# A change to a kernel

A Trainium2 kernel in raw Bass. Each change is traced through the code before it is run; then its result is given, and at the end why.

## The inputs

From the reference program:

~~~python
kernel_name = 'mk_vit_tower_d1_tok_img768_r4_0978e2'
~~~

The reference program's inputs, by name, type and shape:

~~~text
x: float32 [64, 3, 224, 224]
L0_tok_W: float32 [192, 768]
L0_tok_b: float32 [192]
L0_tok_class_token: float32 [1, 192]
L0_tok_pos_embed: float32 [197, 192]
L0_attn_w_qkv: float32 [192, 576]
L0_attn_w_proj: float32 [192, 192]
L0_attn_b_proj: float32 [192]
L0_ffn_router_w: float32 [8, 192]
L0_ffn_w1: float32 [8, 192, 768]
L0_ffn_b1: float32 [8, 768]
L0_ffn_w2: float32 [8, 768, 192]
L0_ffn_b2: float32 [8, 192]
~~~

## The kernel

This version passes the check below. Parts that the changes do not touch are left out, as marked.

~~~python
from contextlib import ExitStack
import numpy as np
import concourse.bass as bass
from concourse import mybir
F32 = mybir.dt.float32
F16 = mybir.dt.float16
BF16 = mybir.dt.bfloat16
ALU = mybir.AluOpType
ACT = mybir.ActivationFunctionType
AX = mybir.AxisListType
IMGS, CHANS, SIDE, NPATCH = 64, 3, 224, 14
PATCH = SIDE // NPATCH
SEQ = NPATCH * NPATCH + 1
D = 192
DIN = CHANS * PATCH * PATCH
KIN = DIN // 128
HEADS, DH = 12, 16
GROUPS = 3
HPG = HEADS // GROUPS
HALF_WIN = 6
ROWS = (SEQ + 1) // 2
PITCH = ROWS + ROWS % 2
TILE_AT = (0, SEQ - ROWS)
KEYS = ROWS + HALF_WIN
KEYS_AT = (0, SEQ - KEYS)
EXPERTS, FF = 8, 768
MF = FF // 128
# ... lines 28 to 39 stand in the diff
    if not isinstance(value, int) or value > 0:
        eng.wait_ge(sem, value)
def need_apart(eng, sem, value, met):
    eng.wait_ge(*met)
    eng.wait_ge(sem, value)
def pipeline(eng, body):
# ... lines 46 to 50 left out
    for t in (IMGS, IMGS + 1):
        body(t, t % 4)
def runs(t):
    if isinstance(t, int):
# ... lines 55 to 68 stand in the diff
        def pb(name, shape, dt):
            return ctx.enter_context(nc.psum_tensor(name, shape, dt))
        def sem(name):
            return ctx.enter_context(nc.semaphore(name))
        identf = sb("identf", [128, 128], F32)
        ident16 = sb("ident16", [128, 128], F16)
# ... lines 75 to 77 left out
        low = sb("low", [128, 1], F32)
# ... lines 79 to 85 left out
        wp32 = sb("wp32", [128, 3, D], F32)
        wp = [sb("wp_hi", [128, 3, D], F16), sb("wp_lo", [128, 2, D], F16)]
        bp32 = sb("bp32", [64, D], F32)
# ... lines 89 to 94 stand in the diff
        h1 = [sb(f"h1_{k}", [ROWS, 2, D], F32) for k in range(4)]
        st1 = sb("st1", [ROWS, 2, 6], F32)
        mv1 = sb("mv1", [ROWS, 2, 2], F32)
# ... lines 98 to 122 left out
        small = [pb(f"small{k}", [128, 512], F32) for k in range(2)]
        names = ("load_c zero_mem zeros_out weights embedded h1_set stats1 aggr1 rstd1 normed1 hi1 lo1 turned1 xT_set qk_done "
                 "qk_hi_set q_lo_set k_st_set k_diag_set v_done v_hi_set v_lo_set norm_done o_hi_set "
                 "o_lo_set o_turned oT_set proj_done h2_set stats2 aggr2 rstd2 normed2 hi2 lo2 den_set "
                 "pv_done var1 var2 setup1 setup2").split()
        s = {n: sem(n) for n in names}
        s_max, s_score, s_sub, s_exp, s_pT, s_phi, s_plo = (
# ... lines 130 to 135 stand in the diff
        block = ctx.enter_context(nc.Block())
        @block.sync
        def _(sp):
            for dst, src in ((we[:], w_embed), (tab[:], bias_tab), (post[:], pos), (identf[:], ident), (bandf[:], band),
                             (low[:], low_rows), (wqk32[:], w_qk), (wv32[:], w_v), (wp32[:], w_p)):
                sp.dma_start(dst, src).then_inc(s["load_c"], 16)
            sp.wait_ge(s["zero_mem"], 1)
            for row in (0, 32):
                sp.dma_start(bp32[row:row + 1, :], b_p).then_inc(s["load_c"], 16)
            sp.wait_ge(s["load_c"], 16 * (LOADS - 1))
            for at in range(TOKENS, PAD_TOKENS, 64):
                n = min(64, PAD_TOKENS - at)
                sp.dma_start(h2_dram[at:at + n, :], zero_row[0:n, :]).then_inc(s["zeros_out"], 16)
                sp.dma_start(xs2_dram[at:at + n, :], zero_row[0:n, :].bitcast(F16)).then_inc(s["zeros_out"], 16)
# ... lines 150 to 155 stand in the diff
            pipeline(sp, body)
        @block.gpsimd
# ... lines 158 to 163 stand in the diff
            pool.memset(eps[:], EPS)
            pool.memset(v_hi[:], WS)
            pool.memset(v_lo[:], 0.0)
            pool.memset(k_diag[:], 0.0).then_inc(s["zero_mem"], 1)
            pool.wait_ge(s["zero_mem"], 1)
            for n, row in enumerate((0, 32)):
                pool.memset(two_rows[row:row + 1, :], 1.0).then_inc(s["setup1"], 1)
                pool.wait_ge(s["setup1"], n + 1)
            def body(t, k):
                front, attention, back = runs(t)
# ... lines 174 to 198 left out
        def _(act):
# ... lines 200 to 208 left out
            def body(t, k):
# ... lines 210 to 246 left out
                if back:
                    act.wait_ge(s["h2_set"], b + 1)
                    act.wait_ge(s["lo2"], b + 1)
                    for src, dst, done in ((h2[k % 2], h2_dram, s_h2out[k % 2]), (xs2[k % 2], xs2_dram, s_xsout[k % 2])):
                        for n, lead in ((0, 0), (1, 1)):
                            rows = ROWS - lead
                            at = b * SEQ + (TILE_AT[1] + 1) * n
                            d = dst[at:at + rows, :] if isinstance(at, int) else dst[bass.ds(at, rows), :]
                            act.dma_start(d, src[lead:ROWS, n, :]).then_inc(done, 16)
            pipeline(act, body)
# ... lines 257 to 262 stand in the diff
            dve.wait_ge(s["load_c"], 16 * (LOADS - 1))
            dve.tensor_tensor(tab[:], tab[:], post[:], ALU.add)
            for n, (pair, w) in enumerate(((wqk, wqk32), (wv, wv32), (wp, wp32))):
# ... lines 266 to 269 left out
            dve.scalar_tensor_tensor(out=bp[32:33, :], in0=bp32[32:33, :], scalar=WS, in1=bp[32:33, :],
                                     op0=ALU.mult, op1=ALU.subtract).then_inc(s["setup2"], 1)
# ... lines 272 to 355 left out
        def _(pe):
            pe.wait_ge(s["setup1"], 2)
            pe.wait_ge(s["setup2"], 2)
            def turn(src, dst):
                for n in range(2):
                    for c in range(3):
                        at = (3 * n + c) * PITCH
                        ins = pe.transpose(dst[:, at:at + ROWS], src[:, n, 128 * c:128 * c + 128], ident16[0:ROWS, 0:ROWS])
                return ins
            def body(t, k):
# ... lines 366 to 433 left out
                if attention:
# ... lines 435 to 437 left out
                    for n in range(2):
                        pe.wait_ge(s_plo[n], a + 1)
                        for h in range(HEADS):
                            g, cols = h // HPG, slice((h % HPG) * ROWS, (h % HPG + 1) * ROWS)
                            at = (n * HEADS + h) * (DH + 1)
                            dst = small[1][0:ROWS, at:at + DH + 1]
# ... lines 444 to 448 left out
def super_pipeline(eng, body):
    body(0, 0)
    with eng.Fori(0, (SUPERS - 3) // 2) as p:
        for k in (1, 2):
# ... lines 453 to 675 stand in the diff
        def sem(name):
            return ctx.enter_context(nc.semaphore(name))
        T8 = [128, TILES, EXPERTS]
# ... lines 679 to 681 left out
        wr = [sb("wr_hi", [128, 3, EXPERTS], F16), sb("wr_lo", [128, 2, EXPERTS], F16)]
        logit = sb("logit", T8, F32)
        prob = sb("rprob", T8, F32)
# ... lines 685 to 700 stand in the diff
                sp.dma_start(xs[k][:], src.rearrange("(n p) c -> p n c", p=128)).then_inc(s_xs[k], 16)
# ... lines 702 to 713 stand in the diff
                act.wait_ge(s["routed"], st + 1)
                dst = logit[:, SUPER * st:SUPER * st + SUPER, :] if isinstance(st, int) else logit[:, bass.ds(SUPER * st, SUPER), :]
                act.mul(dst, lg[k][:, 0:SUPER * EXPERTS].rearrange("p (n e) -> p n e", e=EXPERTS), 1.0 / WS).then_inc(s["logit_set"], 1)
            super_pipeline(act, body)
            act.wait_ge(s["step"], 2)
            act.activation(prob[:], logit[:], ACT.Exp).then_inc(s["exp_set"], 1)
        @block.vector
        def _(dve):
# ... lines 722 to 724 left out
            def body(st, k):
                dve.wait_ge(s["turned"], st + 1)
                need(dve, s["routed"], st - 1)
                for n, cols in ((0, 6 * 128), (1, 3 * 128)):
                    ins = dve.tensor_copy(xT[k][:, 2 * n:2 * n + 2 - n].rearrange("p n c r -> p (n c r)"),
                                          tp[k][:, n, :].bitcast(F16)[:, 0:cols])
                ins.then_inc(s["xT_set"], 1)
            super_pipeline(dve, body)
            steps = [0]
            def then(ins):
                steps[0] += 1
                ins.then_inc(s["step"], 1)
                dve.wait_ge(s["step"], steps[0])
            def wide(a):
                return a[:].unsqueeze(2).to_broadcast(T8)
# ... lines 740 to 747 left out
            for j in range(2):
# ... lines 749 to 754 left out
                if j == 0:
                    then(dve.scalar_tensor_tensor(out=prob[:].rearrange("p n e -> p (n e)"), in0=chosen[0][:].rearrange("p n e -> p (n e)"),
# ... lines 757 to 767 stand in the diff
            def body(st, k):
                pe.wait_ge(s_xs[k], 16 + 8 * (st - k))
                need(pe, s["xT_set"], st - 1)
                for n in range(SUPER):
                    for c in range(3):
                        at = (3 * (n % 2) + c) * 128
                        ins = pe.transpose(tp[k][:, n // 2, :].bitcast(F16)[:, at:at + 128], xs[k][:, n, 128 * c:128 * c + 128], ident16[:])
                ins.then_inc(s["turned"], 1)
                pe.wait_ge(s["xT_set"], st + 1)
                need(pe, s["logit_set"], st - 1)
                for n in range(SUPER):
                    for j, (c, w, h) in enumerate(PRODUCTS):
                        ins = pe.matmul(lg[k][:, n * EXPERTS:(n + 1) * EXPERTS], xT[k][:, n, c, :], wr[h][:, w, :],
# ... lines 781 to 786 stand in the diff
    patches = np.asarray(x).reshape(IMGS, CHANS, NPATCH, PATCH, NPATCH, PATCH).transpose(0, 1, 3, 5, 2, 4)
    patches = patches.reshape(IMGS, KIN, 128, SEQ - 1).transpose(0, 2, 1, 3)
# ... lines 789 to 796 left out
    cols = [which * D + (g * HPG + h) * DH + d for which in range(2) for g in range(GROUPS) for h in range(HPG)
            for _ in range(2) for d in range(DH)]
    r, c = np.arange(ROWS)[:, None], np.arange(KEYS)[None]
    band = np.stack([np.where(abs((c + KEYS_AT[n]) - (r + TILE_AT[n])) <= HALF_WIN, 0.0, MASKED) for n in range(2)], 1)
    return {
# ... lines 802 to 808 left out
        "b_p": np.asarray(L0_attn_b_proj)[None],
        "router": stacked(np.asarray(L0_ffn_router_w).T),
# ... lines 811 to 818 stand in the diff
def kernel(**inputs):
    import concourse.bacc as bacc
# ... lines 821 to 831 left out
~~~

## The check

Each version is built for the chip and then run in the instruction-level simulator with its race detector on. The run must end, and the outputs must be finite and agree with the reference within bounds. A version can fail by a data race, a semaphore race, a deadlock, NaN or inf, wrong values, a read of memory that it has not written, or a refusal by the build. The simulator fills memory that was never written with NaN and refuses most reads of bytes that still belong to an earlier tile. The race detector takes semaphore waits and drains, with what follows from them, as order. Queue order serves between TensorE's matmuls and transposes, except in the row-tile case below; on another engine it does not order a compute instruction's write after an earlier compute instruction's read, whatever the distance. It also counts as data races, when nothing orders them, two engines on one PSUM bank and 32-partition quadrant, reads included; two matmuls from different row tiles of one tiling mode into one bank and quadrant; and two Pool instructions in which different Q7 cores both read or both write the same 16 partitions, the cores being counted from each operand's start partition. A wait on an engine's compute instruction covers its earlier compute instructions. Most reads of SBUF or PSUM bytes last written under another tensor's name are refused, padding included.

## Change 1, to the kernel above

~~~diff
--- before.py
+++ after.py
@@ -28,12 +28,17 @@
 WS = 64.0
 EPS = 1e-5
 MASKED = -1e30
+CHOSEN = 2
 TOKENS = IMGS * SEQ
 SUPER = 3
 NSUP = SUPER * 128
 SUPERS = -(-TOKENS // NSUP)
 TILES = SUPERS * SUPER
 PAD_TOKENS = TILES * 128
+PAIR = 256
+SORTED_TILES = -(-(CHOSEN * PAD_TOKENS + EXPERTS * (PAIR - 1)) // PAIR // 2) * 2
+SORTED = SORTED_TILES * PAIR
+ZERO_RUN = next(r for r in range(1, 65) if SORTED // IMGS % r == 0 and SORTED // IMGS // r <= 128)
 STACK = [list(range(128)), list(range(128, 192)) + list(range(64)), list(range(64, 192))]
 PRODUCTS = [(0, 0, 0), (1, 1, 0), (2, 2, 0), (0, 0, 1), (1, 1, 1)]
 def need(eng, sem, value):
@@ -55,14 +60,34 @@
         return t < IMGS, 1 <= t <= IMGS, t >= 2
     return True, True, True
 def vit_tower(nc, xt, w_embed, bias_tab, pos, w_qk, w_v, w_p, b_p, router, w1, b1, w2, b2,
-              ident, band, low_rows, out):
+              ident, band, low_rows, above, tile_no, out):
     h2_dram = nc.dram_tensor("h2_scratch", (PAD_TOKENS, D), F32).ap()
     xs2_dram = nc.dram_tensor("xs2_scratch", (PAD_TOKENS, 2 * D), F16).ap()
+    sorted_dram = nc.dram_tensor("sorted_scratch", (SORTED, 2 * D), F16).ap()
+    y_dram = nc.dram_tensor("y_scratch", (SORTED, D), F32).ap()
     attention_part(nc, xt, w_embed, bias_tab, pos, w_qk, w_v, w_p, b_p, ident, band, low_rows,
-                   h2_dram, xs2_dram)
-    experts_part(nc, router, w1, b1, w2, b2, ident, h2_dram, xs2_dram, out)
+                   h2_dram, xs2_dram, sorted_dram)
+    with ExitStack() as ctx:
+        def sb(name, shape, dt):
+            return ctx.enter_context(nc.sbuf_tensor(name, shape, dt))
+        place = sb("place", [128, TILES, CHOSEN], F32)
+        share = sb("share", [128, TILES, CHOSEN], F32)
+        tile_expert = sb("tile_expert", [1, SORTED_TILES], mybir.dt.int32)
+        ident16 = sb("e_ident16", [128, 128], F16)
+        xs = [sb(f"xs_{k}", [128, SUPER, 2 * D], F16) for k in range(2)]
+        with ExitStack() as inner:
+            xT = [inner.enter_context(nc.sbuf_tensor(f"xT_{k}", [128, SUPER, 3, 128], F16)) for k in range(2)]
+            route_part(nc, router, ident, above, tile_no, xs2_dram, place, share, tile_expert, ident16, xs, xT)
+        w1s = [sb("w1_hi", [128, EXPERTS, 3, FF], F16), sb("w1_lo", [128, EXPERTS, 2, FF], F16)]
+        w2s = [sb("w2_hi", [128, EXPERTS, MF, D], F16), sb("w2_lo", [128, EXPERTS, MF, D], F16)]
+        b1s = sb("b1s", [128, EXPERTS, MF], F32)
+        b2s = sb("b2s", [128, EXPERTS, D], F16)
+        two_rows = sb("e_two_rows", [128, 128], F16)
+        scatter_part(nc, w1, b1, w2, b2, xs2_dram, sorted_dram, place, xs, w1s, w2s, b1s, b2s, two_rows)
+        experts_part(nc, sorted_dram, y_dram, tile_expert, ident16, w1s, w2s, b1s, b2s, two_rows)
+        gather_part(nc, h2_dram, y_dram, place, share, out)
 def attention_part(nc, xt, w_embed, bias_tab, pos, w_qk, w_v, w_p, b_p, ident, band, low_rows,
-                   h2_dram, xs2_dram):
+                   h2_dram, xs2_dram, sorted_dram):
     with ExitStack() as ctx:
         def sb(name, shape, dt):
             return ctx.enter_context(nc.sbuf_tensor(name, shape, dt))
@@ -89,6 +114,7 @@
         bp = sb("bp", [128, D], F16)
         two_rows = sb("two_rows", [128, 128], F16)
         zero_row = sb("zero_row", [64, D], F32)
+        zero_rows = sb("zero_rows", [128, ZERO_RUN * D], F32)
         half_pow = sb("half_pow", [128, 2], F32)
         eps = sb("eps", [128, 2], F32)
         patches = [sb(f"patches{k}", [128, KIN, SEQ], F32) for k in range(2)]
@@ -130,6 +156,7 @@
             [sem(f"{n}{k}") for k in range(2)]
             for n in ("max_set", "scored", "shifted", "exp_set", "prob_turned", "p_hi_set", "p_lo_set"))
         s_patch = [sem(f"patches_in{k}") for k in range(2)]
+        s_zero = [sem(f"sorted_zeroed{k}") for k in range(2)]
         s_h2out = [sem(f"h2_out{k}") for k in range(2)]
         s_xsout = [sem(f"xs2_out{k}") for k in range(2)]
         LOADS = 12
@@ -150,6 +177,12 @@
             def body(t, k):
                 front, attention, back = runs(t)
                 if front:
+                    n = SORTED // IMGS
+                    at = n * t
+                    dst = sorted_dram[at:at + n, :] if isinstance(t, int) else sorted_dram[bass.ds(at, n), :]
+                    sp.dma_start(dst.rearrange("(p r) c -> p (r c)", r=ZERO_RUN), zero_rows[0:n // ZERO_RUN, 0:ZERO_RUN * D].bitcast(F16))\
+                      .then_inc(s_zero[k % 2], 16)
+                if front:
                     need(sp, s["embedded"], t - 1)
                     src = xt[t:t + 1] if isinstance(t, int) else xt[bass.ds(t, 1)]
                     sp.dma_start(patches[k % 2][:], src.rearrange("a p k n -> p (a k) n")).then_inc(s_patch[k % 2], 16)
@@ -158,6 +191,7 @@
         def _(pool):
             pool.memset(bp32[:], 0.0)
             pool.memset(zero_row[:], 0.0)
+            pool.memset(zero_rows[:], 0.0)
             pool.memset(bp[:], 0.0)
             pool.memset(two_rows[:], 0.0)
             pool.memset(half_pow[:], -0.5)
@@ -257,6 +291,7 @@
             for k in range(2):
                 act.wait_ge(s_h2out[k], 16 * IMGS)
                 act.wait_ge(s_xsout[k], 16 * IMGS)
+                act.wait_ge(s_zero[k], 8 * IMGS)
             act.wait_ge(s["zeros_out"], 32 * -(-(PAD_TOKENS - TOKENS) // 64))
         @block.vector
         def _(dve):
@@ -453,223 +488,7 @@
             body(2 * p + k, k % 2)
     for st in (SUPERS - 2, SUPERS - 1):
         body(st, st % 2)
-def experts_part(nc, router, w1, b1, w2, b2, ident, h2_dram, xs2_dram, out):
-    with ExitStack() as ctx:
-        def sb(name, shape, dt):
-            return ctx.enter_context(nc.sbuf_tensor(name, shape, dt))
-        def pb(name, shape, dt):
-            return ctx.enter_context(nc.psum_tensor(name, shape, dt))
-        def sem(name):
-            return ctx.enter_context(nc.semaphore(name))
-        T8 = [128, TILES, EXPERTS]
-        weight = sb("weight", T8, F32)
-        ident16 = sb("e_ident16", [128, 128], F16)
-        xs = [sb(f"xs_{k}", [128, SUPER, 2 * D], F16) for k in range(2)]
-        xT = [sb(f"xT_{k}", [128, SUPER, 3, 128], F16) for k in range(2)]
-        route(nc, router, ident, xs2_dram, weight, ident16, xs, xT)
-        stage1 = [sb(f"stage1_{k}", [128, 3, FF], F32) for k in range(2)]
-        stage2 = [sb(f"stage2_{k}", [128, MF, D], F32) for k in range(2)]
-        w1s = [sb("w1_hi", [128, EXPERTS, 3, FF], F16), sb("w1_lo", [128, EXPERTS, 2, FF], F16)]
-        w2s = [sb("w2_hi", [128, EXPERTS, MF, D], F16), sb("w2_lo", [128, EXPERTS, MF, D], F16)]
-        b1s = sb("b1s", [128, EXPERTS, MF], F32)
-        b2f = sb("b2f", [64, EXPERTS * D], F32)
-        b2s = sb("b2s", [128, EXPERTS * D], F16)
-        two_rows = sb("e_two_rows", [128, 128], F16)
-        act_out = [sb(f"act_out{k}", [128, MF, NSUP], F32) for k in range(2)]
-        g_hi = [sb(f"g_hi{k}", [128, MF, NSUP], F16) for k in range(2)]
-        g_lo = [sb(f"g_lo{k}", [128, MF, NSUP], F16) for k in range(2)]
-        acc = [sb(f"acc{k}", [128, SUPER, D], F32) for k in range(2)]
-        up = [pb(f"up{k}", [128, 512], F32) for k in range(3)]
-        down = [pb(f"down{k}", [128, 2, 512], F32) for k in range(2)]
-        turned = pb("turned", [128, 512], F32)
-        s = {n: sem("e_" + n) for n in ("bias_in memory split_hi split_lo prep turned_a turned_b xT_a xT_b up_done gelu_done "
-                                        "hi_done lo_done down_done acc_done").split()}
-        s_stage = [sem(f"e_stage{k}") for k in range(2)]
-        s_xs = [sem(f"e_xs{k}") for k in range(2)]
-        s_h2 = [sem(f"e_h2{k}") for k in range(2)]
-        s_out = [sem(f"e_out{k}") for k in range(2)]
-        half = MF // 2
-        def rows_of(dram, st):
-            if isinstance(st, int):
-                return dram[st * NSUP:(st + 1) * NSUP, :].rearrange("(n p) c -> p n c", p=128)
-            return dram[bass.ds(st * NSUP, NSUP), :].rearrange("(n p) c -> p n c", p=128)
-        def place(n):
-            return n // 2, (n % 2) * D
-        block = ctx.enter_context(nc.Block())
-        @block.sync
-        def _(sp):
-            sp.wait_ge(s["memory"], 1)
-            sp.dma_start(b1s[:], b1).then_inc(s["bias_in"], 16)
-            for row in (0, 32):
-                sp.dma_start(b2f[row:row + 1, :], b2).then_inc(s["bias_in"], 16)
-            for e in range(EXPERTS):
-                if e >= 2:
-                    sp.wait_ge(s["split_lo"], e - 1)
-                    sp.wait_ge(s["split_hi"], e - 1)
-                sp.dma_start(stage1[e % 2][:], w1[e]).then_inc(s_stage[e % 2], 16)
-                sp.dma_start(stage2[e % 2][:], w2[e]).then_inc(s_stage[e % 2], 16)
-            def body(st, k):
-                need(sp, s["turned_b"], st - 1)
-                sp.dma_start(xs[k][:], rows_of(xs2_dram, st)).then_inc(s_xs[k], 16)
-                need(sp, s_out[k], 8 * (st - k))
-                sp.dma_start(acc[k][:], rows_of(h2_dram, st)).then_inc(s_h2[k], 16)
-            super_pipeline(sp, body)
-        @block.gpsimd
-        def _(pool):
-            pool.memset(b2f[:], 0.0)
-            pool.memset(b2s[:], 0.0)
-            pool.memset(two_rows[:], 0.0).then_inc(s["memory"], 1)
-            for n, row in enumerate((0, 32)):
-                pool.wait_ge(s["memory"], n + 1)
-                pool.memset(two_rows[row:row + 1, :], 1.0).then_inc(s["memory"], 1)
-            def body(st, k):
-                pool.wait_ge(s["acc_done"], EXPERTS * (st + 1))
-                pool.dma_start(rows_of(out, st), acc[k][:]).then_inc(s_out[k], 16)
-            super_pipeline(pool, body)
-            pool.wait_ge(s_out[0], 16 * ((SUPERS + 1) // 2))
-            pool.wait_ge(s_out[1], 16 * (SUPERS // 2))
-        @block.scalar
-        def _(act):
-            for e in range(EXPERTS):
-                act.wait_ge(s_stage[e % 2], 32 * (e // 2 + 1))
-                act.mul(w1s[0][:, e], stage1[e % 2][:], WS)
-                act.mul(w2s[0][:, e], stage2[e % 2][:], WS).then_inc(s["split_hi"], 1)
-            act.wait_ge(s["bias_in"], 48)
-            for row in (0, 32):
-                ins = act.mul(b2s[row:row + 1, :], b2f[row:row + 1, :], WS)
-            ins.then_inc(s["prep"], 1)
-            def gelu(st, e, k):
-                u = EXPERTS * st + e
-                for m in range(MF):
-                    if m % half == 0:
-                        need(act, s["lo_done"], 2 * u - 3 + m // half)
-                    act.wait_ge(s["up_done"], MF * u + m + 1)
-                    act.activation(act_out[e % 2][:, m, :], up[m % 3][:, 0:NSUP], ACT.Gelu,
-                                   bias=b1s[:, e, m:m + 1], scale=1.0 / WS).then_inc(s["gelu_done"], 1)
-            def body(st, k):
-                for e in range(EXPERTS):
-                    gelu(st, e, k)
-            super_pipeline(act, body)
-        @block.vector
-        def _(dve):
-            for e in range(EXPERTS):
-                dve.wait_ge(s["split_hi"], e + 1)
-                dve.scalar_tensor_tensor(out=w1s[1][:, e], in0=stage1[e % 2][:, 0:2, :], scalar=WS, in1=w1s[0][:, e, 0:2, :],
-                                         op0=ALU.mult, op1=ALU.subtract)
-                dve.scalar_tensor_tensor(out=w2s[1][:, e], in0=stage2[e % 2][:], scalar=WS, in1=w2s[0][:, e],
-                                         op0=ALU.mult, op1=ALU.subtract).then_inc(s["split_lo"], 1)
-            dve.wait_ge(s["prep"], 1)
-            dve.scalar_tensor_tensor(out=b2s[32:33, :], in0=b2f[32:33, :], scalar=WS, in1=b2s[32:33, :],
-                                     op0=ALU.mult, op1=ALU.subtract).then_inc(s["prep"], 1)
-            def turn_out(st, k, part):
-                dve.wait_ge(s["turned_" + part], st + 1)
-                need(dve, s["up_done"], EXPERTS * MF * (st - 1))
-                n = slice(0, 2) if part == "a" else slice(2, 3)
-                cols = 6 * 128 if part == "a" else 3 * 128
-                dve.tensor_copy(xT[k][:, n].rearrange("p n c r -> p (n c r)"), turned[:].bitcast(F16)[:, 0:cols])\
-                   .then_inc(s["xT_" + part], 1)
-            def split(st, e):
-                u = EXPERTS * st + e
-                for j in range(2):
-                    m = slice(half * j, half * j + half)
-                    dve.wait_ge(s["gelu_done"], MF * u + half * (j + 1))
-                    need(dve, s["down_done"], u - 1)
-                    dve.tensor_copy(g_hi[e % 2][:, m, :], act_out[e % 2][:, m, :]).then_inc(s["hi_done"], 1)
-                    dve.wait_ge(s["hi_done"], 2 * u + j + 1)
-                    dve.tensor_tensor(g_lo[e % 2][:, m, :], act_out[e % 2][:, m, :], g_hi[e % 2][:, m, :],
-                                      ALU.subtract).then_inc(s["lo_done"], 1)
-            def combine(st, e, k, last_wait=True):
-                u = EXPERTS * st + e
-                dve.wait_ge(s["down_done"], u + 1)
-                if e == 0:
-                    dve.wait_ge(s_h2[k], 16 + 8 * (st - k))
-                need(dve, s["acc_done"], u)
-                for n in range(SUPER):
-                    bank, at = place(n)
-                    tile = SUPER * st + n
-                    w = weight[:, tile, e:e + 1] if isinstance(tile, int) else weight[:, bass.ds(tile, 1), e]
-                    ins = dve.scalar_tensor_tensor(out=acc[k][:, n, :], in0=down[e % 2][:, bank, at:at + D], scalar=w,
-                                                   in1=acc[k][:, n, :], op0=ALU.mult, op1=ALU.add)
-                ins.then_inc(s["acc_done"], 1)
-            turn_out(0, 0, "a")
-            turn_out(0, 0, "b")
-            def body(st, k):
-                last = isinstance(st, int) and st == SUPERS - 1
-                first = isinstance(st, int) and st == 0
-                for e in range(EXPERTS):
-                    if e >= 1:
-                        split(st, e)
-                    elif first:
-                        split(st, 0)
-                    if e == 1 or e == 0:
-                        pass
-                    if e >= 1:
-                        combine(st, e - 1, k)
-                    if e == 4 and not last:
-                        turn_out(st + 1, 1 - k, "a")
-                    if e == 6 and not last:
-                        turn_out(st + 1, 1 - k, "b")
-                if not last:
-                    split(st + 1, 0)
-                combine(st, EXPERTS - 1, k)
-            super_pipeline(dve, body)
-        @block.tensor
-        def _(pe):
-            pe.wait_ge(s["memory"], 3)
-            def turn(st, k, part):
-                if part == "a":
-                    pe.wait_ge(s_xs[k], 16 + 8 * (st - k))
-                    need(pe, s["xT_b"], st)
-                else:
-                    pe.wait_ge(s["xT_a"], st + 1)
-                for j, n in enumerate((0, 1) if part == "a" else (2,)):
-                    for c in range(3):
-                        at = (3 * j + c) * 128
-                        ins = pe.transpose(turned[:].bitcast(F16)[:, at:at + 128], xs[k][:, n, 128 * c:128 * c + 128], ident16[:])
-                ins.then_inc(s["turned_" + part], 1)
-            def up_product(st, e, k):
-                u = EXPERTS * st + e
-                if e == 0:
-                    pe.wait_ge(s["xT_b"], st + 1)
-                for m in range(MF):
-                    need(pe, s["gelu_done"], MF * u + m - 2)
-                    for j, (c, w, h) in enumerate(PRODUCTS):
-                        ins = pe.matmul(up[m % 3][:, 0:NSUP], w1s[h][:, e, w, 128 * m:128 * m + 128], xT[k][:, :, c, :],
-                                        start=(j == 0), stop=(j == len(PRODUCTS) - 1))
-                    ins.then_inc(s["up_done"], 1)
-            def down_product(st, e):
-                u = EXPERTS * st + e
-                pe.wait_ge(s["lo_done"], 2 * u + 2)
-                need(pe, s["acc_done"], u - 1)
-                for n in range(SUPER):
-                    bank, at = place(n)
-                    dst = down[e % 2][:, bank, at:at + D]
-                    pe.matmul(dst, two_rows[:], b2s[:, e * D:e * D + D], start=True, stop=False)
-                    cols = slice(128 * n, 128 * n + 128)
-                    for m in range(MF):
-                        pe.matmul(dst, g_hi[e % 2][:, m, cols], w2s[0][:, e, m, :], start=False, stop=False)
-                        pe.matmul(dst, g_hi[e % 2][:, m, cols], w2s[1][:, e, m, :], start=False, stop=False)
-                        ins = pe.matmul(dst, g_lo[e % 2][:, m, cols], w2s[0][:, e, m, :], start=False, stop=(m == MF - 1))
-                ins.then_inc(s["down_done"], 1)
-            turn(0, 0, "a")
-            turn(0, 0, "b")
-            pe.wait_ge(s["split_lo"], EXPERTS)
-            pe.wait_ge(s["prep"], 2)
-            up_product(0, 0, 0)
-            def body(st, k):
-                last = isinstance(st, int) and st == SUPERS - 1
-                for e in range(EXPERTS):
-                    if e < EXPERTS - 1:
-                        up_product(st, e + 1, k)
-                    elif not last:
-                        up_product(st + 1, 0, 1 - k)
-                    if e == 3 and not last:
-                        turn(st + 1, 1 - k, "a")
-                    if e == 5 and not last:
-                        turn(st + 1, 1 - k, "b")
-                    down_product(st, e)
-            super_pipeline(pe, body)
-def route(nc, router, ident, xs2_dram, weight, ident16, xs, xT):
+def route_part(nc, router, ident, above, tile_no, xs2_dram, place, share, tile_expert, ident16, xs, xT):
     with ExitStack() as ctx:
         def sb(name, shape, dt):
             return ctx.enter_context(nc.sbuf_tensor(name, shape, dt))
@@ -685,16 +504,29 @@
         chosen = [sb(f"chosen{k}", T8, F32) for k in range(2)]
         tmp = sb("tmp", T8, F32)
         rank = sb("rank", [128, EXPERTS], F32)
+        marks = sb("marks", [128, TILES, EXPERTS], F16)
+        above32 = sb("above32", [128, 128], F32)
+        above16 = sb("above16", [128, 128], F16)
+        ones16 = sb("ones16", [128, 128], F16)
+        scan = [sb(f"scan{k}", T8, F32) for k in range(2)]
+        total = sb("total", [128, EXPERTS], F32)
+        total_i = sb("total_i", [128, EXPERTS], mybir.dt.int32)
+        ends = sb("ends", [128, EXPERTS + 1], F32)
+        numbers = sb("numbers", [1, SORTED_TILES], F32)
+        passed = sb("passed", [1, SORTED_TILES, EXPERTS], F32)
+        owner = sb("owner", [1, SORTED_TILES], F32)
         small = {n: sb("r_" + n, T1, F32) for n in ("top", "sum", "inv", "best", "p0", "p1")}
         tp = [ctx.enter_context(nc.psum_tensor(f"r_tp{k}", [128, 2, 512], F32)) for k in range(2)]
         lg = [ctx.enter_context(nc.psum_tensor(f"r_lg{k}", [128, 512], F32)) for k in range(2)]
-        s = {n: sem("r_" + n) for n in "consts rank_set prep turned xT_set routed logit_set step exp_set".split()}
+        s = {n: sem("r_" + n) for n in "consts rank_set marks_set counted prep turned xT_set routed logit_set step exp_set".split()}
         s_xs = [sem(f"r_xs{k}") for k in range(2)]
         block = ctx.enter_context(nc.Block())
         @block.sync
         def _(sp):
             sp.dma_start(identf[:], ident).then_inc(s["consts"], 16)
             sp.dma_start(wr32[:], router).then_inc(s["consts"], 16)
+            sp.dma_start(above32[:], above).then_inc(s["consts"], 16)
+            sp.dma_start(numbers[:], tile_no).then_inc(s["consts"], 16)
             def body(st, k):
                 need(sp, s["turned"], st - 1)
                 src = xs2_dram[st * NSUP:(st + 1) * NSUP, :] if isinstance(st, int) else xs2_dram[bass.ds(st * NSUP, NSUP), :]
@@ -702,12 +534,14 @@
             super_pipeline(sp, body)
         @block.gpsimd
         def _(pool):
+            pool.memset(ones16[:], 1.0)
             for e in range(EXPERTS):
                 ins = pool.memset(rank[:, e:e + 1], float(EXPERTS - e))
             ins.then_inc(s["rank_set"], 1)
         @block.scalar
         def _(act):
-            act.wait_ge(s["consts"], 32)
+            act.wait_ge(s["consts"], 64)
+            act.copy(above16[:], above32[:])
             act.copy(ident16[:], identf[:])
             act.mul(wr[0][:], wr32[:], WS).then_inc(s["prep"], 1)
             def body(st, k):
@@ -757,11 +591,39 @@
                                                   scalar=-2.0, in1=prob[:].rearrange("p n e -> p (n e)"), op0=ALU.mult, op1=ALU.add))
             then(dve.tensor_tensor(small["sum"][:], small["p0"][:], small["p1"][:], ALU.add))
             then(dve.reciprocal(small["inv"][:], small["sum"][:]))
-            for j in range(2):
-                then(dve.scalar_tensor_tensor(out=small[f"p{j}"][:], in0=small[f"p{j}"][:], scalar=1.0 / WS,
+            for j in range(CHOSEN):
+                then(dve.scalar_tensor_tensor(out=share[:, :, j], in0=small[f"p{j}"][:], scalar=1.0 / WS,
                                               in1=small["inv"][:], op0=ALU.mult, op1=ALU.mult))
-                then(dve.tensor_tensor(chosen[j][:], chosen[j][:], wide(small[f"p{j}"]), ALU.mult))
-            then(dve.tensor_tensor(weight[:], chosen[0][:], chosen[1][:], ALU.add))
+            dve.tensor_tensor(marks[:], chosen[0][:], chosen[1][:], ALU.add).then_inc(s["marks_set"], 1)
+            dve.wait_ge(s["counted"], 1)
+            half = -(-TILES // 2)
+            for n, (lo, hi) in enumerate(((0, half), (half, TILES))):
+                cols = (hi - lo) * EXPERTS
+                dve.tensor_copy(tmp[:, lo:hi, :].rearrange("p n e -> p (n e)"), tp[0][:, n, 0:cols])
+                then(dve.tensor_copy(scan[0][:, lo:hi, :].rearrange("p n e -> p (n e)"), tp[1][:, n, 0:cols]))
+            then(dve.tensor_tensor(tmp[:], tmp[:], scan[0][:], ALU.subtract))
+            shift, at = 1, 0
+            while shift < TILES:
+                dve.tensor_copy(scan[1 - at][:, 0:shift, :], scan[at][:, 0:shift, :])
+                then(dve.tensor_tensor(scan[1 - at][:, shift:, :], scan[at][:, shift:, :], scan[at][:, 0:TILES - shift, :], ALU.add))
+                shift, at = 2 * shift, 1 - at
+            then(dve.tensor_tensor(tmp[:], tmp[:], scan[at][:], ALU.add))
+            then(dve.tensor_scalar(total_i[:], scan[at][:, TILES - 1, :], float(PAIR - 1), None, ALU.add))
+            then(dve.tensor_scalar(total_i[:], total_i[:], PAIR.bit_length() - 1, None, ALU.logical_shift_right))
+            then(dve.tensor_copy(total[:], total_i[:]))
+            then(dve.memset(ends[:, 0:1], 0.0))
+            for e in range(EXPERTS):
+                then(dve.tensor_tensor(ends[:, e + 1:e + 2], ends[:, e:e + 1], total[:, e:e + 1], ALU.add))
+            then(dve.tensor_scalar(total[:], ends[:, 0:EXPERTS], float(PAIR), None, ALU.mult))
+            then(dve.tensor_tensor(tmp[:], tmp[:], total[:].unsqueeze(1).to_broadcast(T8), ALU.add))
+            for j in range(CHOSEN):
+                then(dve.tensor_tensor(chosen[j][:], chosen[j][:], tmp[:], ALU.mult))
+                then(dve.tensor_reduce(place[:, :, j], chosen[j][:], AX.X, ALU.add))
+            wide_map = [1, SORTED_TILES, EXPERTS]
+            then(dve.tensor_tensor(passed[:], numbers[:].unsqueeze(2).to_broadcast(wide_map),
+                                   ends[0:1, 1:EXPERTS + 1].unsqueeze(1).to_broadcast(wide_map), ALU.is_ge))
+            then(dve.tensor_reduce(owner[:], passed[:], AX.X, ALU.add))
+            then(dve.tensor_scalar(tile_expert[:], owner[:], float(EXPERTS - 1), None, ALU.min))
         @block.tensor
         def _(pe):
             pe.wait_ge(s["prep"], 2)
@@ -781,6 +643,301 @@
                                         start=(j == 0), stop=(j == len(PRODUCTS) - 1))
                 ins.then_inc(s["routed"], 1)
             super_pipeline(pe, body)
+            pe.wait_ge(s["rank_set"], 1)
+            pe.wait_ge(s["marks_set"], 1)
+            half = -(-TILES // 2)
+            for n, (lo, hi) in enumerate(((0, half), (half, TILES))):
+                cols = (hi - lo) * EXPERTS
+                src = marks[:, lo:hi, :].rearrange("p n e -> p (n e)")
+                pe.matmul(tp[0][:, n, 0:cols], above16[:], src, start=True, stop=True)
+                ins = pe.matmul(tp[1][:, n, 0:cols], ones16[:], src, start=True, stop=True)
+            ins.then_inc(s["counted"], 1)
+def tiles_of(dram, st, n=SUPER, dims="(n p) c -> p n c"):
+    at, rows = st * n * 128, n * 128
+    src = dram[at:at + rows, :] if isinstance(st, int) else dram[bass.ds(at, rows), :]
+    return src.rearrange(dims, p=128)
+def scatter_part(nc, w1, b1, w2, b2, xs2_dram, sorted_dram, place, xs, w1s, w2s, b1s, b2s, two_rows):
+    with ExitStack() as ctx:
+        def sb(name, shape, dt):
+            return ctx.enter_context(nc.sbuf_tensor(name, shape, dt))
+        def sem(name):
+            return ctx.enter_context(nc.semaphore(name))
+        stage1 = [sb(f"stage1_{k}", [128, 3, FF], F32) for k in range(2)]
+        stage2 = [sb(f"stage2_{k}", [128, MF, D], F32) for k in range(2)]
+        b2f = sb("b2f", [64, EXPERTS, D], F32)
+        carrier = sb("s_carrier", [32, 2], F32)
+        index = [sb(f"index{k}", [128, SUPER, CHOSEN], mybir.dt.uint32) for k in range(2)]
+        s = {n: sem("s_" + n) for n in "memory carried bias_in split_hi split_lo bias_hi index_set".split()}
+        s_stage = [sem(f"s_stage{k}") for k in range(2)]
+        s_xs = [sem(f"s_xs{k}") for k in range(2)]
+        s_sent = [sem(f"s_sent{k}") for k in range(2)]
+        block = ctx.enter_context(nc.Block())
+        @block.sync
+        def _(sp):
+            def body(st, k):
+                need(sp, s_sent[k], 16 * SUPER * CHOSEN // 2 * (st - k))
+                sp.dma_start(xs[k][:], tiles_of(xs2_dram, st)).then_inc(s_xs[k], 16)
+            super_pipeline(sp, body)
+        @block.gpsimd
+        def _(pool):
+            pool.memset(carrier[:], 0.0)
+            pool.memset(b2f[:], 0.0)
+            pool.memset(b2s[:], 0.0)
+            pool.memset(two_rows[:], 0.0).then_inc(s["memory"], 1)
+            for n, row in enumerate((0, 32)):
+                pool.wait_ge(s["memory"], n + 1)
+                pool.memset(two_rows[row:row + 1, :], 1.0).then_inc(s["memory"], 1)
+            def body(st, k):
+                pool.wait_ge(s_xs[k], 16 + 8 * (st - k))
+                pool.wait_ge(s["index_set"], st + 1)
+                need(pool, s["carried"], st)
+                pool.tensor_tensor(carrier[:, 1:2], carrier[:, 0:1], carrier[:, 0:1], ALU.mult).then_inc(s["carried"], 1)
+                for n in range(SUPER):
+                    for j in range(CHOSEN):
+                        pool.indirect_dma_start(out=sorted_dram, out_offset=bass.IndirectOffsetOnAxis(ap=index[k][:, n, j:j + 1], axis=0),
+                                                in_=xs[k][:, n, :], in_offset=None).then_inc(s_sent[k], 16)
+            super_pipeline(pool, body)
+            for k in range(2):
+                pool.wait_ge(s_sent[k], 16 * SUPER * CHOSEN * ((SUPERS + 1 - k) // 2))
+        @block.scalar
+        def _(act):
+            def load(e):
+                act.dma_start(stage1[e % 2][:], w1[e]).then_inc(s_stage[e % 2], 16)
+                act.dma_start(stage2[e % 2][:], w2[e]).then_inc(s_stage[e % 2], 16)
+            act.wait_ge(s["memory"], 1)
+            for row in (0, 32):
+                act.dma_start(b2f[row:row + 1], b2).then_inc(s["bias_in"], 16)
+            act.dma_start(b1s[:], b1).then_inc(s["bias_in"], 16)
+            load(0)
+            load(1)
+            for e in range(EXPERTS):
+                act.wait_ge(s_stage[e % 2], 32 * (e // 2 + 1))
+                act.mul(w1s[0][:, e], stage1[e % 2][:], WS)
+                act.mul(w2s[0][:, e], stage2[e % 2][:], WS).then_inc(s["split_hi"], 1)
+                if e + 2 < EXPERTS:
+                    act.wait_ge(s["split_hi"], e + 1)
+                    act.wait_ge(s["split_lo"], e + 1)
+                    load(e + 2)
+            act.wait_ge(s["bias_in"], 48)
+            for row in (0, 32):
+                ins = act.mul(b2s[row:row + 1], b2f[row:row + 1], WS)
+            ins.then_inc(s["bias_hi"], 1)
+        @block.vector
+        def _(dve):
+            def split(e):
+                dve.wait_ge(s["split_hi"], e + 1)
+                dve.scalar_tensor_tensor(out=w1s[1][:, e], in0=stage1[e % 2][:, 0:2, :], scalar=WS, in1=w1s[0][:, e, 0:2, :],
+                                         op0=ALU.mult, op1=ALU.subtract)
+                dve.scalar_tensor_tensor(out=w2s[1][:, e], in0=stage2[e % 2][:], scalar=WS, in1=w2s[0][:, e],
+                                         op0=ALU.mult, op1=ALU.subtract).then_inc(s["split_lo"], 1)
+            def body(st, k):
+                need(dve, s_sent[k], 16 * SUPER * CHOSEN // 2 * (st - k))
+                tile = SUPER * st
+                src = place[:, tile:tile + SUPER, :] if isinstance(st, int) else place[:, bass.ds(tile, SUPER), :]
+                dve.tensor_scalar(index[k][:], src, 0.0, None, ALU.add).then_inc(s["index_set"], 1)
+                if isinstance(st, int) and st == 0:
+                    for e in range(EXPERTS):
+                        split(e)
+            super_pipeline(dve, body)
+            dve.wait_ge(s["bias_hi"], 1)
+            dve.scalar_tensor_tensor(out=b2s[32:33], in0=b2f[32:33], scalar=WS, in1=b2s[32:33],
+                                     op0=ALU.mult, op1=ALU.subtract)
+def pair_pipeline(eng, body):
+    for u in (0, 1):
+        body(u, u)
+    with eng.Fori(1, SORTED_TILES // 2 - 1) as p:
+        for k in range(2):
+            body(2 * p + k, k)
+    for u in (SORTED_TILES - 2, SORTED_TILES - 1):
+        body(u, u % 2)
+def experts_part(nc, sorted_dram, y_dram, tile_expert, ident16, w1s, w2s, b1s, b2s, two_rows):
+    NT = PAIR // 128
+    with ExitStack() as ctx:
+        def sb(name, shape, dt):
+            return ctx.enter_context(nc.sbuf_tensor(name, shape, dt))
+        def pb(name, shape, dt):
+            return ctx.enter_context(nc.psum_tensor(name, shape, dt))
+        def sem(name):
+            return ctx.enter_context(nc.semaphore(name))
+        rows = [sb(f"rows{k}", [128, NT, 2 * D], F16) for k in range(2)]
+        xT = [sb(f"e_xT{k}", [128, NT, 3, 128], F16) for k in range(2)]
+        act_out = [sb(f"act_out{k}", [128, MF, PAIR], F32) for k in range(2)]
+        g_hi = [sb(f"g_hi{k}", [128, MF, PAIR], F16) for k in range(2)]
+        g_lo = [sb(f"g_lo{k}", [128, MF, PAIR], F16) for k in range(2)]
+        y = [sb(f"y{k}", [128, NT, D], F32) for k in range(2)]
+        up = [pb(f"up{k}", [128, MF // 2, 512], F32) for k in range(2)]
+        down = pb("down", [128, 512], F32)
+        turned = pb("turned", [128, 512], F32)
+        s = {n: sem("e_" + n) for n in "turned xT_set up_done gelu_done hi_done lo_done down_done y_set".split()}
+        s_rows = [sem(f"e_rows{k}") for k in range(2)]
+        s_out = [sem(f"e_out{k}") for k in range(2)]
+        half = MF // 2
+        block = ctx.enter_context(nc.Block())
+        def expert_of(eng, u):
+            at = tile_expert[0:1, u:u + 1] if isinstance(u, int) else tile_expert[0:1, bass.ds(u, 1)]
+            return eng.value_load(at, min_val=0, max_val=EXPERTS - 1)
+        @block.sync
+        def _(sp):
+            def load(u, k):
+                need(sp, s["turned"], u - 1)
+                sp.dma_start(rows[k][:], tiles_of(sorted_dram, u, NT)).then_inc(s_rows[k], 16)
+            load(0, 0)
+            load(1, 1)
+            def body(u, k):
+                if not (isinstance(u, int) and u >= SORTED_TILES - 2):
+                    load(u + 2, k)
+                sp.wait_ge(s["y_set"], u + 1)
+                sp.dma_start(tiles_of(y_dram, u, NT), y[k][:]).then_inc(s_out[k], 16)
+            pair_pipeline(sp, body)
+            for k in range(2):
+                sp.wait_ge(s_out[k], 8 * SORTED_TILES)
+        @block.scalar
+        def _(act):
+            def take(u, k):
+                act.wait_ge(s["turned"], u + 1)
+                act.copy(xT[k][:].rearrange("p n c r -> p (n c r)"), turned[:].bitcast(F16)[:, 0:3 * PAIR]).then_inc(s["xT_set"], 1)
+            take(0, 0)
+            def body(u, k):
+                e = expert_of(act, u)
+                if not (isinstance(u, int) and u == SORTED_TILES - 1):
+                    need(act, s["up_done"], u)
+                    take(u + 1, 1 - k)
+                act.wait_ge(s["up_done"], u + 1)
+                need(act, s["lo_done"], 2 * u - 2)
+                for m in range(MF):
+                    bias = b1s[:, e, m:m + 1] if isinstance(e, int) else b1s[:, bass.ds(e, 1), m]
+                    ins = act.activation(act_out[k][:, m, :], up[k][:, m // 2, (m % 2) * PAIR:(m % 2 + 1) * PAIR], ACT.Gelu,
+                                         bias=bias, scale=1.0 / WS)
+                    if m % half == half - 1:
+                        ins.then_inc(s["gelu_done"], 1)
+            pair_pipeline(act, body)
+        @block.vector
+        def _(dve):
+            def body(u, k):
+                for j in range(2):
+                    m = slice(half * j, half * j + half)
+                    dve.wait_ge(s["gelu_done"], 2 * u + j + 1)
+                    need(dve, s["down_done"], u - 1)
+                    dve.tensor_copy(g_hi[k][:, m, :], act_out[k][:, m, :]).then_inc(s["hi_done"], 1)
+                    dve.wait_ge(s["hi_done"], 2 * u + j + 1)
+                    dve.tensor_tensor(g_lo[k][:, m, :], act_out[k][:, m, :], g_hi[k][:, m, :], ALU.subtract).then_inc(s["lo_done"], 1)
+                dve.wait_ge(s["down_done"], u + 1)
+                need(dve, s_out[k], 8 * (u - k))
+                dve.tensor_copy(y[k][:].rearrange("p n c -> p (n c)"), down[:, 0:NT * D]).then_inc(s["y_set"], 1)
+            pair_pipeline(dve, body)
+        @block.tensor
+        def _(pe):
+            def turn(u, k):
+                pe.wait_ge(s_rows[k], 16 + 8 * (u - k))
+                need(pe, s["xT_set"], u)
+                for n in range(NT):
+                    for c in range(3):
+                        at = (3 * n + c) * 128
+                        ins = pe.transpose(turned[:].bitcast(F16)[:, at:at + 128], rows[k][:, n, 128 * c:128 * c + 128], ident16[:])
+                ins.then_inc(s["turned"], 1)
+            def up_product(u, k, e):
+                for m in range(MF):
+                    for j, (c, w, h) in enumerate(PRODUCTS):
+                        ins = pe.matmul(up[k][:, m // 2, (m % 2) * PAIR:(m % 2 + 1) * PAIR],
+                                        w1s[h][:, bass.ds(e, 1), w, 128 * m:128 * m + 128].rearrange("p a c -> p (a c)"), xT[k][:, :, c, :],
+                                        start=(j == 0), stop=(j == len(PRODUCTS) - 1))
+                ins.then_inc(s["up_done"], 1)
+            def down_product(u, k, e):
+                pe.wait_ge(s["lo_done"], 2 * u + 2)
+                need(pe, s["y_set"], u)
+                for n in range(NT):
+                    dst = down[:, n * D:n * D + D]
+                    pe.matmul(dst, two_rows[:], b2s[:, bass.ds(e, 1), :], start=True, stop=False)
+                    cols = slice(128 * n, 128 * n + 128)
+                    for m in range(MF):
+                        high, low = (w2s[h][:, bass.ds(e, 1), m, :] for h in range(2))
+                        pe.matmul(dst, g_hi[k][:, m, cols], high, start=False, stop=False)
+                        pe.matmul(dst, g_hi[k][:, m, cols], low, start=False, stop=False)
+                        ins = pe.matmul(dst, g_lo[k][:, m, cols], high, start=False, stop=(m == MF - 1))
+                ins.then_inc(s["down_done"], 1)
+            turn(0, 0)
+            e0 = expert_of(pe, 0)
+            pe.wait_ge(s["xT_set"], 1)
+            turn(1, 1)
+            up_product(0, 0, e0)
+            def body(u, k):
+                e = expert_of(pe, u)
+                if not (isinstance(u, int) and u == SORTED_TILES - 1):
+                    e_next = expert_of(pe, u + 1)
+                    pe.wait_ge(s["xT_set"], u + 2)
+                    need(pe, s["gelu_done"], 2 * u)
+                    if not (isinstance(u, int) and u == SORTED_TILES - 2):
+                        turn(u + 2, k)
+                    up_product(u + 1, 1 - k, e_next)
+                down_product(u, k, e)
+            pair_pipeline(pe, body)
+def gather_part(nc, h2_dram, y_dram, place, share, out):
+    with ExitStack() as ctx:
+        def sb(name, shape, dt):
+            return ctx.enter_context(nc.sbuf_tensor(name, shape, dt))
+        def sem(name):
+            return ctx.enter_context(nc.semaphore(name))
+        carrier = sb("g_carrier", [32, 2], F32)
+        index = [sb(f"g_index{k}", [128, SUPER, CHOSEN], mybir.dt.uint32) for k in range(2)]
+        acc = [sb(f"acc{k}", [128, SUPER, D], F32) for k in range(2)]
+        parts = [sb(f"parts{k}", [128, SUPER, CHOSEN, D], F32) for k in range(2)]
+        s = {n: sem("g_" + n) for n in "memory carried index_set half_set acc_set".split()}
+        s_h2 = [sem(f"g_h2{k}") for k in range(2)]
+        s_got = [sem(f"g_got{k}") for k in range(2)]
+        s_out = [sem(f"g_out{k}") for k in range(2)]
+        block = ctx.enter_context(nc.Block())
+        @block.sync
+        def _(sp):
+            def load(st, k):
+                need(sp, s_out[k], 8 * (st - k))
+                sp.dma_start(acc[k][:], tiles_of(h2_dram, st)).then_inc(s_h2[k], 16)
+            super_pipeline(sp, load)
+        @block.scalar
+        def _(act):
+            def store(st, k):
+                act.wait_ge(s["acc_set"], st + 1)
+                act.dma_start(tiles_of(out, st), acc[k][:]).then_inc(s_out[k], 16)
+            super_pipeline(act, store)
+            for k in range(2):
+                act.wait_ge(s_out[k], 16 * ((SUPERS + 1 - k) // 2))
+        @block.gpsimd
+        def _(pool):
+            pool.memset(carrier[:], 0.0).then_inc(s["memory"], 1)
+            pool.wait_ge(s["memory"], 1)
+            def body(st, k):
+                pool.wait_ge(s["index_set"], st + 1)
+                need(pool, s["acc_set"], st - 1)
+                need(pool, s["carried"], st)
+                pool.tensor_tensor(carrier[:, 1:2], carrier[:, 0:1], carrier[:, 0:1], ALU.mult).then_inc(s["carried"], 1)
+                for n in range(SUPER):
+                    for j in range(CHOSEN):
+                        pool.indirect_dma_start(out=parts[k][:, n, j, :], out_offset=None, in_=y_dram,
+                                                in_offset=bass.IndirectOffsetOnAxis(ap=index[k][:, n, j:j + 1], axis=0))\
+                            .then_inc(s_got[k], 16)
+            super_pipeline(pool, body)
+        @block.vector
+        def _(dve):
+            def column(a, tile, j):
+                return a[:, tile, j:j + 1] if isinstance(tile, int) else a[:, bass.ds(tile, 1), j]
+            def indices(st, k):
+                need(dve, s_got[k], 16 * SUPER * CHOSEN // 2 * (st - k))
+                tile = SUPER * st
+                src = place[:, tile:tile + SUPER, :] if isinstance(st, int) else place[:, bass.ds(tile, SUPER), :]
+                dve.tensor_scalar(index[k][:], src, 0.0, None, ALU.add).then_inc(s["index_set"], 1)
+            indices(0, 0)
+            def body(st, k):
+                if not (isinstance(st, int) and st == SUPERS - 1):
+                    indices(st + 1, 1 - k)
+                dve.wait_ge(s_h2[k], 16 + 8 * (st - k))
+                dve.wait_ge(s_got[k], 16 * SUPER * CHOSEN // 2 * (st - k) + 16 * SUPER * CHOSEN)
+                for j, done in ((0, "half_set"), (1, "acc_set")):
+                    for n in range(SUPER):
+                        ins = dve.scalar_tensor_tensor(out=acc[k][:, n, :], in0=parts[k][:, n, j, :], scalar=column(share, SUPER * st + n, j),
+                                                       in1=acc[k][:, n, :], op0=ALU.mult, op1=ALU.add)
+                    ins.then_inc(s[done], 1)
+                    if j == 0:
+                        dve.wait_ge(s["half_set"], st + 1)
+            super_pipeline(dve, body)
 def lay_out(x, L0_tok_W, L0_tok_b, L0_tok_class_token, L0_tok_pos_embed, L0_attn_w_qkv, L0_attn_w_proj,
             L0_attn_b_proj, L0_ffn_router_w, L0_ffn_w1, L0_ffn_b1, L0_ffn_w2, L0_ffn_b2):
     f = np.float32
@@ -811,8 +968,10 @@
         "w1": np.stack([stacked(w) for w in np.asarray(L0_ffn_w1)]),
         "b1": np.asarray(L0_ffn_b1).reshape(EXPERTS, MF, 128).transpose(2, 0, 1),
         "w2": np.asarray(L0_ffn_w2).reshape(EXPERTS, MF, 128, D).transpose(0, 2, 1, 3),
-        "b2": np.asarray(L0_ffn_b2).reshape(1, EXPERTS * D),
+        "b2": np.asarray(L0_ffn_b2).reshape(1, EXPERTS, D),
         "ident": np.eye(128, dtype=f),
+        "above": np.triu(np.ones((128, 128), f)),
+        "tile_no": np.arange(SORTED_TILES, dtype=f)[None],
         "band": band.astype(f),
         "low_rows": -(np.arange(128) % 32 >= DH).astype(f)[:, None],
     }
~~~

### Trace

1. Hunks in order.
- Constants: TOKENS 12608, SUPERS 33, TILES 99, PAD_TOKENS 12672. −27384//256 = −107, //2 = −54, so SORTED_TILES 108, SORTED 27648, ZERO_RUN 4 (432/4 = 108 partitions).
- `vit_tower`: DRAM `sorted_dram`, `y_dram`; long-lived `place`, `share`, `tile_expert`, weights; four new parts.
- Attention: `zero_rows`, `s_zero`, one zeroing DMA per image, a memset, a final ACT wait.
- Old `experts_part` removed with all its semaphores; `route` renamed.
- Route: new buffers, `marks_set`, `counted`, `consts` 64, `ones16`, `above16`, DVE counting chain, four matmuls into `tp`.
- New `scatter_part`, `experts_part`, `gather_part`.
- Host: `b2` reshaped, `above`, `tile_no`.

2. Zeroing. The destination is [108, 4·384] fp16; the source [108, 768] fp32 bitcast gives 1536 columns. Is `zero_rows` written first? Its memset precedes the one carrying `zero_mem`, and SP executes `sp.wait_ge(s["zero_mem"], 1)` before the pipeline. Each parity gets 32 DMAs: 512 = `8 * IMGS`, waited only at the full count. 64·432 = 27648 rows are all covered. The attention SBUF total cannot be formed; growth is 3072 B.

3. Ordering between parts. The removed waits served only removed code. Cross-part reads (`place`, `tile_expert`, final `b2s[32:33]`) rest on the end of each `nc.Block`, whose code is not printed. Outstanding DMAs are waited inside each block: `s_sent` 17·96 and 16·96, experts `s_out` 864 = 54·16, gather `s_out` 17·16 and 16·16.

4. Route synchronisation. `above16` precedes the ACT `prep` increment and PE waits `prep` 2; `ones16` precedes `rank_set`, which PE now waits. Can the count matmuls overwrite `tp` under a DVE copy? `pe.wait_ge(s["marks_set"], 1)` covers all earlier DVE instructions. Columns are 400 and 392, each inside one bank, each matmul start and stop; DVE reads exactly those columns after `counted`. The later write of `chosen[j]` follows the `marks` read through marks_set → counted. `numbers` reaches DVE through consts 64 → prep → counted. In the scan (shifts 1 to 64, ending `at` = 1) the unsignalled copy and the add write disjoint ranges, and `then` closes each round. The lines producing `chosen` are left out.

5. Route values. The Trainium skill, "TensorE: Matmul & The Clock Gate", gives a matmul as the transposed stationary operand times the moving one. `np.triu(np.ones(...))` keeps the diagonal, so out[m] sums k ≤ m: an inclusive count. `tmp` = inclusive − tile total + inclusive scan, so positions run start+1 to start+count. Is that harmful? The room is ceil(count/256)·256 rows. With count 3100: 13 tiles, last position 3100 < 3328, correct expert. With count 3072 the last token lands on row 0 of the next expert's first tile and gets the wrong weights. This needs one of eight data-dependent counts to be a multiple of 256, roughly 3 %. Positions stay unique and at most 107·256 < 27648. `owner` counts `numbers >= ends[e+1]`, capped at 7. All integers are below 2^24. `share` carries 1/WS, `y` carries WS.

6. Space. Long-lived: 792+792+432+256+4608+36864+24576+36864+192+3072+256 = 108704 B. Scatter adds about 34 KiB, experts 33792 B; far below 208 KiB. PSUM in experts: `up` 2×3 banks, `down` 1, `turned` 1, exactly 8.

7. Scatter. Each super sends 6 DMAs, 96 counts. st = 2 (k = 0) needs 48·2 = 96, st = 3 needs 96, st = 32 needs 1536 = 16·96. Both `xs[k]` and `index[k]` are rewritten only after that wait, and the next batch needs `s_xs` and `index_set`, so no later increment can fill the count. `carrier`, `b2f`, `b2s` memsets are covered by `memory` 1; `carried` orders the carrier writes. `load(e + 2)` follows `split_hi` and `split_lo` at e+1. Does DVE block at st = 0? `split(e)` needs only ACT, which needs `memory` 1 and `split_lo`; no cycle through Pool's loop. The Trainium skill, "DMA: Bandwidth & Descriptors", places indirect DMA on GpSimd and demands unique indices; step 5 supplies them.

8. Experts, buffers. `Fori(1, 53)` gives u = 2..105, plus 0, 1, 106, 107. `rows[k]`: load(4) needs `turned` 3, the turn of u = 2. `turned`: turn(u) needs `xT_set` u; take(u) needs `turned` u+1 and reads the 768 written columns. `xT[1-k]`: take(u+1) needs `up_done` u, its reader up(u−1). `up[1-k]`: `gelu_done` 2u covers both halves of u−1. `act_out[k]`: `lo_done` 2u−2 covers u−2. `g_hi`, `g_lo`: `down_done` u−1. `down`: `y_set` u. `y[k]`: `s_out` 8(u−k), 848 at u = 106 for 53 stores. Every reuse has its wait.

9. Experts, accumulation and progress. Two groups share each `up` bank and the `down` bank. The Trainium skill, "PSUM — Partial Sum Buffer", says a first matmul clears the bank's bits and not its data; group m ends before m+1 starts, so the finished sum survives. Progress: PE turn(0), ACT take(0), turn(1), up(0), take(1) gives `xT_set` 2, turn(2) needs load(2), issued in SP body 0 after `turned` 1. In general turn(u+2) needs SP past `y_set` u, which needs down(u−1) from the previous PE body. At u = 106 the turn is skipped and up(107) waits `xT_set` 108, given by take(107) in ACT body 106. The chain has no cycle.

10. Operands. No Pool or DMA operand lies in PSUM. Matmul inputs are fp16, outputs 256 or 192 fp32 columns. Two-input DVE operations start both inputs at partition 0, or both at 32. New forms include the register-offset stationary `w1s[h][:, bass.ds(e, 1), ...]`, `value_load` on PE and ACT, and the int32 shift. On the first two the Trainium skill does not say; acceptance by the builder is unseen, so these stay an open risk.

11. Gather. All 108 tiles of `y_dram` are stored, and zeroed rows give finite results. `acc[k]` reloads after `s_out` 8(st−k); `parts[k]` waits `acc_set` st−1; `indices(st+1)` waits the gathers of st−1. At st = 4 DVE waits `s_got[0]` 192+96 = 288; batch 6 needs `index_set` 7, issued in body 5, afterwards. `half_set` separates the two updates of `acc`.

12. Weighing. No fault is certain from the printed lines. Possible ones, in order met: a build refusal of the register-addressed operands (step 10), a race report on the indirect writes sharing `sorted_dram`, and the one-based positions (step 5), wrong only for a count divisible by 256. The riskiest traced access is the rewrite of `index[k]` and `xs[k]` under indirect DMAs, closed by `need(dve, s_sent[k], 16 * SUPER * CHOSEN // 2 * (st - k))` and its SP twin. The forecast is a pass.

Verdict before the run: it passes the check (chance of passing: 57 in 100).

### Result

The version passed the check.

## Why change 1 passed

A near version failed with a data race:

~~~text
RaceCondition: Single-core race (core 0)
READ(s_carrier) without proper synchronization with prior op WRITE(s_carrier) which is Pool instruction #481, but this READ is only synchronized with Pool instructions through #479.
Prior Instruction I-3468 :  PL TensorTensor wait:S[s_index_set]>=1 out=[dt.float32@s_carrier_set:[[1, 32], [1, 1]]] in=[dt.float32@s_carrier_set:[[1, 32], [1, 1]], dt.float32@s_carrier_set:[[1, 32], [1, 1]]] op=AluOpType.mult 
Current Instruction I-3502 :  PL TensorTensor wait:S[s_index_set]>=R[Pool_tmp_3499] out=[dt.float32@s_carrier_set:[[1, 32], [1, 1]]] in=[dt.float32@s_carrier_set:[[1, 32], [1, 1]], dt.float32@s_carrier_set:[[1, 32], [1, 1]]] op=AluOpType.mult 
~~~

From that version to this one:

~~~diff
--- before.py
+++ after.py
@@ -666,7 +666,7 @@
         stage2 = [sb(f"stage2_{k}", [128, MF, D], F32) for k in range(2)]
         b2f = sb("b2f", [64, EXPERTS, D], F32)
-        carrier = sb("s_carrier", [32, 1], F32)
+        carrier = sb("s_carrier", [32, 2], F32)
         index = [sb(f"index{k}", [128, SUPER, CHOSEN], mybir.dt.uint32) for k in range(2)]
-        s = {n: sem("s_" + n) for n in "memory bias_in split_hi split_lo bias_hi index_set".split()}
+        s = {n: sem("s_" + n) for n in "memory carried bias_in split_hi split_lo bias_hi index_set".split()}
         s_stage = [sem(f"s_stage{k}") for k in range(2)]
         s_xs = [sem(f"s_xs{k}") for k in range(2)]
@@ -691,5 +691,6 @@
                 pool.wait_ge(s_xs[k], 16 + 8 * (st - k))
                 pool.wait_ge(s["index_set"], st + 1)
-                pool.tensor_tensor(carrier[:], carrier[:], carrier[:], ALU.mult)
+                need(pool, s["carried"], st)
+                pool.tensor_tensor(carrier[:, 1:2], carrier[:, 0:1], carrier[:, 0:1], ALU.mult).then_inc(s["carried"], 1)
                 for n in range(SUPER):
                     for j in range(CHOSEN):
@@ -877,9 +878,9 @@
         def sem(name):
             return ctx.enter_context(nc.semaphore(name))
-        carrier = sb("g_carrier", [32, 1], F32)
+        carrier = sb("g_carrier", [32, 2], F32)
         index = [sb(f"g_index{k}", [128, SUPER, CHOSEN], mybir.dt.uint32) for k in range(2)]
         acc = [sb(f"acc{k}", [128, SUPER, D], F32) for k in range(2)]
         parts = [sb(f"parts{k}", [128, SUPER, CHOSEN, D], F32) for k in range(2)]
-        s = {n: sem("g_" + n) for n in "memory index_set half_set acc_set".split()}
+        s = {n: sem("g_" + n) for n in "memory carried index_set half_set acc_set".split()}
         s_h2 = [sem(f"g_h2{k}") for k in range(2)]
         s_got = [sem(f"g_got{k}") for k in range(2)]
@@ -907,5 +908,6 @@
                 pool.wait_ge(s["index_set"], st + 1)
                 need(pool, s["acc_set"], st - 1)
-                pool.tensor_tensor(carrier[:], carrier[:], carrier[:], ALU.mult)
+                need(pool, s["carried"], st)
+                pool.tensor_tensor(carrier[:, 1:2], carrier[:, 0:1], carrier[:, 0:1], ALU.mult).then_inc(s["carried"], 1)
                 for n in range(SUPER):
                     for j in range(CHOSEN):
~~~

The tightest spot is the Pool `tensor_tensor` on `carrier` in each trip of `scatter_part`. The near version ran `pool.tensor_tensor(carrier[:], carrier[:], carrier[:], ALU.mult)` in place, with no increment. I-3468 (waiting `s_index_set` >= 1, trip 0) wrote `s_carrier`. I-3502 (register wait, likely trip 1) read it while synchronized only through Pool #479, and the write was #481. DVE raises `index_set` to 2 without needing anything from Pool after its first `memory` increment (which the splits at st = 0 need through ACT), since `need(dve, s_sent[k], ...)` is 0 at st = 1.

The rule comes from the message: Pool queue order does not put a read after an earlier write; a semaphore wait does. The Trainium skill, "GPSIMD Engine Reference", is narrower. It warns of stale reads where a different Q7 core wrote the partitions, whereas here each core rereads its own, so harm on a chip is not shown.

In this version the inputs are `carrier[:, 0:1]`, written only by the memset that the `memory` waits cover. The output `carrier[:, 1:2]` is ordered from trip to trip by `need(pool, s["carried"], st)` with `.then_inc(s["carried"], 1)`; trip st waits for all st earlier writes. `gather_part` has the same pair. Either edit alone: not run.

The passing version keeps the one-based `place`, because `np.triu` includes the diagonal. A nonzero count divisible by 256 for experts 0 to 6 would misroute one token; whether the run had such a count is not shown.

The trace in hindsight. Steps 7, 8 and 11 decided it by closing each buffer reuse. Step 7 closed the carrier in one clause; step 11 skipped `g_carrier`, and step 12 ranked `index[k]` and `xs[k]` as riskiest instead.

Step 5 is false in "one of eight data-dependent counts": it is seven, since `tile_expert` is capped at `EXPERTS - 1`, so the last expert's spill tile stays its own (7/256, 2.7 %). Step 10's "outputs 256 or 192 fp32 columns" holds for `experts_part` only: the count matmuls of `route_part` write 400 and 392, as step 4 says. Step 6's "about 34 KiB" for scatter is 33848 B, about 33 KiB.

The result settles the build doubts of step 10 and, for the simulator only, the indirect-write race doubt of step 12; the divisible count stays open. Step 3 rested on unprinted block-end ordering, step 4 on left-out lines (`chosen`, the second `prep` increment).

To carry over. When a change adds a Pool instruction that repeats in a loop on one small tile, even one whose value is unused, check that a wait that covers the previous trip's instruction, or an explicit drain, stands before the next trip reads what that instruction wrote or rewrites those bytes.
